# A change to a kernel

A Trainium2 kernel in raw Bass. Each change is traced through the code before it is run; then its result is given, and at the end why.

## The inputs

From the reference program:

~~~python
kernel_name = 'mk_cond_seq_d1_seqx_r2_8215a7'
~~~

The reference program's inputs, by name, type and shape:

~~~text
x: float32 [4, 1024, 512]
cond_1024: float32 [4, 512]
L0_cond_g1: float32 [1]
L0_cond_g2: float32 [1]
L0_cond_gq: float32 [1]
L0_cond_gk: float32 [1]
L0_cond_Wqkv: float32 [1536, 512]
L0_cond_bqkv: float32 [1536]
L0_cond_Wproj: float32 [512, 512]
L0_cond_bproj: float32 [512]
L0_cond_Wfc1: float32 [2048, 512]
L0_cond_bfc1: float32 [2048]
L0_cond_Wfc2: float32 [512, 2048]
L0_cond_bfc2: float32 [512]
L0_cond_Wada: float32 [3072, 512]
L0_cond_bada: float32 [3072]
~~~

## The kernel

This version passes the check below. Parts that the changes do not touch are left out, as marked.

~~~python
from contextlib import ExitStack
import concourse.bass as bass
from concourse import mybir
F32 = mybir.dt.float32
F32R = mybir.dt.float32r
ALU = mybir.AluOpType
ACT = mybir.ActivationFunctionType
P = 128
B, T, D = 4, 1024, 512
H, DH = 16, 32
FF = 4 * D
KT = D // P
HG = P // DH
NG = H // HG
CH = 512
NH = T // CH
NT = T // P
CT = CH // P
NC = B * NH
STEPS = NH * NT
BSTEPS = NG * STEPS
ADDS = NT - 1
NM = FF // P
RING = 3
# ... lines 25 to 30 stand in the diff
UNITS = (("k", 0), ("q", 0), ("k", 1), ("q", 1))
NU = len(UNITS)
BUNITS = NG * NU
def products(*steps):
    return {sum(steps[:u]) + i: (u, i, steps[u]) for u in range(NU) for i in range(steps[u])}
SLOW = [products(4, 4, 4, 4)] * (NG - 2) + [products(3, 3, 3, 3)]
SLOW_END = [{st: u for st, (u, i, steps) in t.items() if i == steps - 1} for t in SLOW]
FAST = {3: ("v", 0), 4: ("v", 1), 5: ("v", 2), 6: ("u", 0), 7: ("u", 1), 8: ("v", 3), 9: ("v", 4),
        10: ("u", 2), 11: ("u", 3), 12: ("v", 5), 13: ("v", 6), 14: ("v", 7)}
FAST_END = {s: x[1] for s, x in FAST.items() if x[0] == "u"}
FAST_V = {s: x[1] for s, x in FAST.items() if x[0] == "v"}
def later(table, steps):
    return {s + steps: x for s, x in table.items()}
def of_batch(slow, tight, fast):
    table = {}
    for g in range(NG):
        after = (slow, tight, fast)[max(0, g - NG + 3)]
        for st, u in later(SLOW_END[g] if g < NG - 1 else FAST_END, after).items():
            table[g * STEPS + st] = (0, g + 1, u) if g < NG - 1 else (1, 0, u)
    return {l % BSTEPS: (ahead - l // BSTEPS, g, u) for l, (ahead, g, u) in table.items()}
RAW, SUM, INV, FIN = of_batch(1, 1, 1), of_batch(3, 2, 2), of_batch(4, 3, 3), of_batch(5, 4, 4)
# ... lines 52 to 58 left out
ROWS, COMPACT, INVERT, INVERTED, SPREAD, OUT = 1, 2, 4, 4, 5, 7
SEEN = HG * CH // P
def full(ap):
    return ap.bitcast(F32)
def build_setup(nc, small, dram, wq_hi, wq_lo):
    with ExitStack() as ctx:
        def sb(name, shape, dt=F32):
            return ctx.enter_context(nc.sbuf_tensor(name, shape, dt))
        def sem(name):
            return ctx.enter_context(nc.semaphore(name))
# ... lines 69 to 71 left out
        ada = sb("ada", [B, NA * CH])
        bada = sb("bada_rows", [B, NA * CH])
        cT = sb("cT", [P, KT, B])
        ce = sb("c_exp", [P, KT, B])
        cs = sb("c_sigmoid", [P, KT, B])
        silu = small["silu"][:].rearrange("p (k b) -> p k b", k=KT)
# ... lines 78 to 85 left out
        high, low, gain_chain, zeroed, masks = sem("high"), sem("low"), sem("gain_chain"), sem("zeroed"), sem("masks")
        block = ctx.enter_context(nc.Block())
        @block.sync
        def _(sp):
            sp.dma_start(cT[:], dram["cT"].rearrange("(k p) b -> p k b", p=P)).then_inc(c_in, 16)
            for n, g in enumerate(("g1", "g2", "gq", "gk")):
                sp.dma_start(gains[:, n:n + 1], dram[g].rearrange("(a n) -> a n", a=1).broadcast_to([P, 1])).then_inc(gain_in, 16)
            sp.dma_start(bada[:], dram["bada"][0:NA * CH].rearrange("(a n) -> a n", a=1).broadcast_to([B, NA * CH])).then_inc(bias_in, 16)
            for n in range(NA):
                sp.dma_start(wada[:, :, n * CH:(n + 1) * CH],
                             dram["wadaT"][:, n * CH:(n + 1) * CH].rearrange("(k p) n -> p k n", p=P)).then_inc(wada_in[n], 16)
            sp.wait_ge(ada_out, NA)
            sp.dma_start(dram["ada_b"], ada[:]).then_inc(ada_stored, 16)
            sp.wait_ge(ada_stored, 16)
        @block.gpsimd
        def _(pool):
            ident, bones = small["ident"], small["head_ones"]
            pool.memset(ident[:], 0.0).then_inc(zeroed, 1)
            pool.memset(bones[:], 0.0).then_inc(zeroed, 1)
# ... lines 105 to 116 stand in the diff
            def load(n):
                act.dma_start(wstage[:, :, n * D:(n + 1) * D],
                              dram["wqkvT"][:, n * D:(n + 1) * D].rearrange("(k p) n -> p k n", p=P)).then_inc(wqkv_in[n], 16)
            load(0)
            act.preload_act_table_set("natural_log_exp_and_others")
            act.wait_ge(c_in, 16)
            nc.scalar.activation(ce[:], cT[:], ACT.Exp, scale=-1.0).then_inc(exp_c, 1)
            act.wait_ge(wada_in[0], 16)
            load(1)
            load(2)
            for n in range(3):
                s = slice(n * D, (n + 1) * D)
                act.wait_ge(wqkv_in[n], 16)
                nc.scalar.activation(wq_hi[:, :, s], wstage[:, :, s], ACT.Copy).then_inc(high, 1)
        @block.tensor
        def _(pe):
            pe.wait_ge(silu_c, 1)
            for n in range(NA):
                pe.wait_ge(wada_in[n], 16)
                for k in range(KT):
                    mm = nc.tensor.matmul(pa[n][0:B, :], silu[:, k, :], wada[:, k, n * CH:(n + 1) * CH],
# ... lines 138 to 140 left out
        def _(dve):
            dve.wait_ge(exp_c, 1)
            nc.vector.tensor_scalar(ce[:], ce[:], 1.0, None, ALU.add).then_inc(sig_c, 1)
# ... lines 144 to 146 left out
            nc.vector.tensor_tensor(silu, cT[:], cs[:], ALU.mult).then_inc(silu_c, 1)
            dve.wait_ge(gain_in, 64)
            nc.vector.tensor_scalar(small["x_gain"][:], gains[:, 0:1], float(D) ** 0.5, None, ALU.mult).then_inc(gain_chain, 1)
            nc.vector.tensor_scalar(small["y_gain"][:], gains[:, 1:2], float(D) ** 0.5, None, ALU.mult).then_inc(gain_chain, 1)
            nc.vector.tensor_scalar(small["s_gain"][:], gains[:, 2:3], gains[:, 3:4], float(DH) ** 0.5,
                                    ALU.mult, ALU.mult).then_inc(gain_chain, 1)
            dve.wait_ge(gain_chain, 3)
            nc.vector.tensor_scalar(tmp[:, 0:1], small["s_gain"][:], -1.0, None, ALU.mult).then_inc(gain_chain, 1)
            dve.wait_ge(gain_chain, 4)
            nc.vector.tensor_tensor(tmp[:, 1:2], tmp[:, 0:1], small["s_gain"][:], ALU.max).then_inc(gain_chain, 1)
            dve.wait_ge(gain_chain, 5)
            nc.vector.tensor_scalar(tmp[:, 2:3], tmp[:, 1:2], -1.0, SAFE, ALU.mult, ALU.add).then_inc(gain_chain, 1)
            dve.wait_ge(gain_chain, 6)
            nc.vector.tensor_scalar(small["shift"][:], tmp[:, 2:3], 0.0, None, ALU.min).then_inc(gain_chain, 1)
            for n in range(3):
                s = slice(n * D, (n + 1) * D)
# ... lines 163 to 165 left out
            for n in range(NA):
                dve.wait_ge(ada_mm, n + 1)
                s = slice(n * CH, (n + 1) * CH)
                nc.vector.tensor_tensor(ada[:, s], pa[n][0:B, :], bada[:, s], ALU.add).then_inc(ada_out, 1)
def build_attention(nc, small, dram, wq_hi, wq_lo):
    with ExitStack() as ctx:
        def sb(name, shape, dt=F32):
            return ctx.enter_context(nc.sbuf_tensor(name, shape, dt))
        def sem(name):
            return ctx.enter_context(nc.semaphore(name))
# ... lines 176 to 179 left out
        k_stack = [sb(f"k_stack{s}", [P, HG, T], F32R) for s in range(2)]
        q_stack = [sb(f"q_stack{h}", [P, HG, CH], F32R) for h in range(NH)]
        probs = [sb(f"probs{s}", [P, HG, CH]) for s in range(RING)]
        sums = sb("sums", [P, HG, CH])
        raw = [sb(f"raw{s}", [P, CH]) for s in range(2)]
        squares = sb("squares", [P, CH])
        norms = sb("norms", [P, CH])
# ... lines 187 to 197 left out
        x_sq = sb("x_sq", [P, NT])
        x_sqc = sb("x_sqc", [P, NT])
        x_inv = sb("x_inv", [P, NT])
        scores = [ctx.enter_context(nc.psum_tensor(f"scores{p}", [P, 2, CH], F32)) for p in range(2)]
        pv = [ctx.enter_context(nc.psum_tensor(f"pv{h}", [P, CH], F32)) for h in range(NH)]
        gemm = ctx.enter_context(nc.psum_tensor("gemm", [P, CH], F32))
        aux = ctx.enter_context(nc.psum_tensor("aux", [P, CH], F32))
        ada_w = [t[:] for t in probs] + [sums[:]]
        ada_rows = [slice(i * DH, i * DH + B) for i in range(NA_LATER)]
        silu = small["silu"][:].rearrange("p (k b) -> p k b", k=KT)
        ada_w_in = [sem(f"ada_w_in{i}") for i in range(NA_LATER)]
        ada_bias_in, ada_mm, ada_made, ada_stored = sem("ada_bias_in"), sem("ada_mm_later"), sem("ada_made"), sem("ada_stored_later")
        ADA_LOAD = {3 + 2 * i: i for i in range(NA_LATER)}
        ADA_MM, ADA_MADE, ADA_STORED = 12, 13, 14
        const_in = sem("const_in")
        mod_in, mod_ready = sem("mod_in"), sem("mod_ready")
        x_in = [sem(f"x_in{s}") for s in range(XS)]
        stat, stat_clamped, inv_done, x_normed = sem("stat"), sem("stat_clamped"), sem("inv_done"), sem("x_normed")
# ... lines 216 to 227 stand in the diff
        block = ctx.enter_context(nc.Block())
        def unit_no(b, g, u):
            return b * BUNITS + g * NU + u
        def half_no(b, g, h):
            return b * (NG * NH) + g * NH + h
        def step_no(b, g, st):
            return b * BSTEPS + g * STEPS + st
        def spread_no(b, hh):
            return b * (NG * NH - 1) + hh
# ... lines 237 to 246 stand in the diff
            ahead, group, u = stage.get(g * STEPS + st, (None, None, None)) if st < STEPS else (None, None, None)
            if ahead is None or (ahead == 1 and not more) or (ahead == 0 and alone):
                return None
            return b + ahead, group, u
        def tile_at(table_fast, b, g, st, more):
            at = st - (NG - 1 - g) * STEPS
            return (b + 1, table_fast[at]) if more and at in table_fast else None
        def stages(attend, b_of_loop):
            for st in range(min(FAST_STAT), STEPS + 1):
                attend(-1, NG - 1, st, True, alone=True)
            with b_of_loop(0, B - 1) as b:
                for g in range(NG):
                    for st in range(STEPS):
                        attend(b, g, st, True)
                attend(b, NG - 1, STEPS, True)
            for g in range(NG):
                for st in range(STEPS):
                    attend(B - 1, g, st, False)
            attend(B - 1, NG - 1, STEPS, False)
        @block.sync
        def _(sp):
# ... lines 268 to 270 left out
            def step(b, g, st, more, alone=False):
                fin = unit_at(FIN, b, g, st, more, alone)
                t = tile_at(FAST_STAT, b, g, st, more)
                if (alone and st == min(FAST_STAT)) or (more and g == NG - 2 and st == STEPS - NT):
# ... lines 275 to 285 left out
                hh = None if alone else ended_at(g, st, OUT)
                if hh is not None:
                    store_o(b, hh)
                if fin:
                    fb, fg, u = fin
                    which, half = UNITS[u]
                    n = unit_no(fb, fg, u)
# ... lines 293 to 296 left out
                    src = scratch.rearrange("c (h d) n -> c d h n", h=HG)
                    if which == "k":
                        dst, got = k_stack[fg % 2][:, :, half * CH:(half + 1) * CH], k_in[fg % 2][half]
                        first_step = (fb * NG + fg - 1) * STEPS
                        if alone:
                            first_step = 0
                    else:
                        dst, got = q_stack[half], q_in[half]
                        if not alone:
                            sp.wait_ge(qk_mm, 2 * ((fb * NG + fg - 1) * STEPS + (half + 1) * NT))
                    if which == "k" and not alone:
                        sp.wait_ge(qk_mm, 2 * first_step)
                    for a in range(2):
                        for c in range(2):
                            r = slice((2 * a + c) * DH, (2 * a + c + 1) * DH)
                            part = a if which == "k" else c
                            sp.dma_start(full(dst[r]), src[part]).then_inc(got, 16)
                if not alone and st == STEPS:
                    store_o(b, NG * NH - 1)
                if alone and st == ADA_STORED:
                    sp.wait_ge(ada_made, NA_LATER)
                    for i, r in enumerate(ada_rows):
                        for h in range(NH):
                            sp.dma_start(dram["ada_c"].rearrange("(b h) n -> b h n", h=NH)[:, h, i * CH:(i + 1) * CH], o_out[r, :]).then_inc(ada_stored, 16)
            def store_o(b, hh):
                sp.wait_ge(o_done, b * NG * NH + hh + 1)
                sp.dma_start(dram["heads_out"][b * NH + hh % NH, (hh // NH) * P:(hh // NH + 1) * P, :], o_out[:]).then_inc(o_stored, 16)
            stages(step, sp.Fori)
            sp.wait_ge(o_stored, 16 * B * NG * NH)
            sp.wait_ge(ada_stored, 16 * NA_LATER * NH)
        @block.tensor
        def _(pe):
            def qk(b, g, st, p):
# ... lines 330 to 337 left out
                if st > 0 or g > 0:
                    pe.wait_ge(exp_done, 2 * (n - 1) + p + 1)
                else:
                    pe.wait_ge(exp_done, 2 * BSTEPS * b)
                for i in range(2):
                    h = 2 * p + i
                    mm = nc.tensor.matmul(scores[p][:, i, :], k_stack[s][:, h, j * P:(j + 1) * P], q_stack[half][:, h, :],
                                          start=True, stop=True)
                mm.then_inc(qk_mm, 1)
            def weigh(b, l):
                g, st = l // STEPS, l % STEPS
                half, j = st // NT, st % NT
                n = b * BSTEPS + l
                pe.wait_ge(exp_done, 2 * n + 2)
                if g == 0 and half == 0:
                    pe.wait_ge(v_copied, b * NT + j + 1)
                if j == 0:
                    pe.wait_ge(o_done, b * NG * NH + max(0, g * NH + half - NH + 1))
                for h in range(HG):
                    mm = nc.tensor.matmul(pv[half][h * DH:(h + 1) * DH, :], v_now[:, j, (g * HG + h) * DH:(g * HG + h + 1) * DH],
# ... lines 358 to 365 stand in the diff
                mm.then_inc(rs_mm, 1)
            def aux_wait(waits):
                for s, v in waits:
                    pe.wait_ge(s, v)
            def aux_before(b, g, st, more, alone, kind):
                first = g * STEPS + st + (kind == "turn")
                coming = [(l // BSTEPS + SUM[l % BSTEPS][0], *SUM[l % BSTEPS][1:]) for l in range(first, first + BSTEPS)
                          if l % BSTEPS in SUM]
# ... lines 374 to 380 stand in the diff
                    ended = sum(1 for m in range(NT + ROWS, l + 1, NT) if m < l or kind != "rows")
                    done.append((rows_moved, b * NG * NH + ended))
                return done
            def gemm_free(b, g, st):
                fast = g == NG - 1
                if fast:
                    pe.wait_ge(v_moved, (b + 1) * NT + sum(1 for s in FAST_V if s < st))
                    pe.wait_ge(raw_done, unit_no(b + 1, 0, 0) + sum(1 for s in FAST_END if s < st))
                else:
                    pe.wait_ge(v_moved, (b + 1) * NT)
                    pe.wait_ge(raw_done, unit_no(b, g + 1, SLOW[g][st][0]))
            def unit_products(b, g, u, lo, hi):
                which, half = UNITS[u]
                at = (0 if which == "q" else D) + g * P
                c = slice(half * CH, (half + 1) * CH)
                terms = [(w, h, k) for k in range(KT) for w, h in ((wq_hi, h_hi), (wq_hi, h_lo), (wq_lo, h_hi))]
                for n in range(lo, hi):
                    w, h, k = terms[n]
# ... lines 399 to 401 left out
            def v_products(t, lo, hi):
                c = slice(t * P, (t + 1) * P)
# ... lines 404 to 409 left out
            def fill(b, g, st, more, part, alone):
# ... lines 411 to 430 left out
                if part == 1:
                    un = unit_at(SUM, b, g, st, more, alone)
                    if un:
                        pe.wait_ge(sq_done, unit_no(*un) + 1)
                        aux_wait(aux_before(b, g, st, more, alone, "squares"))
                        nc.tensor.matmul(aux[:], small["head_ones"][:], squares[:], start=True, stop=True).then_inc(ss_mm, 1)
                    t = tile_at(FAST_TURN, b, g, st, more)
                    if t:
                        pe.wait_ge(x_normed, t[0] * NT + t[1] + 1)
                        aux_wait(aux_before(b, g, st, more, alone, "turn"))
                        for k in range(KT):
                            mm = nc.tensor.transpose(aux[:, k * P:(k + 1) * P], xt[t[1] % XS][:, k * P:(k + 1) * P], small["ident"][:])
                        mm.then_inc(turned, 1)
            def step(b, g, st, more, alone=False):
                l = g * STEPS + st
                if alone:
# ... lines 447 to 455 left out
                    if st == STEPS:
                        pe.wait_ge(ada_made, NA_LATER)
                    return
                if st == STEPS:
                    weigh(b, l - 1)
                    row_sums(b, NG * NH - 1, aux_before(b, g, st, more, False, "rows"))
                    return
                qk(b, g, st, 0)
                fill(b, g, st, more, 0, False)
                qk(b, g, st, 1)
                if l > NT and l % NT == ROWS:
                    row_sums(b, l // NT - 1, aux_before(b, g, st, more, False, "rows"))
                fill(b, g, st, more, 1, False)
                if l > 0:
                    weigh(b, l - 1)
            stages(step, pe.Fori)
        @block.scalar
        def _(act):
            act.preload_act_table_set("natural_log_exp_and_others")
            def step(b, g, st, more, alone=False):
                l = g * STEPS + st
                if alone and st in ADA_LOAD:
                    i = ADA_LOAD[st]
                    cols = slice((NA_NOW + i) * CH, (NA_NOW + i + 1) * CH)
                    act.dma_start(ada_w[i], dram["wadaT"][:, cols].rearrange("(k p) n -> p k n", p=P)).then_inc(ada_w_in[i], 16)
# ... lines 481 to 486 stand in the diff
                    nc.scalar.activation(h_hi[:, :, t[1] * P:(t[1] + 1) * P], h_full[:], ACT.Copy).then_inc(hi_done, 1)
                for p in range(2):
                    if not alone and st < STEPS:
# ... lines 490 to 502 stand in the diff
                hh = None if alone else ended_at(g, st, ROWS)
                if hh is not None:
                    n = b * NG * NH + hh
                    act.wait_ge(rs_mm, n + 1)
                    act.wait_ge(o_done, n)
                    nc.scalar.activation(inverse[:], aux[:], ACT.Copy).then_inc(rows_moved, 1)
                    act.wait_ge(rows_moved, n + 1)
                    act.dma_start(dram["rows"], inverse[0:P:DH, :]).then_inc(rows_stored, 16)
                hh = None if alone else ended_at(g, st, COMPACT)
                if hh is not None:
                    act.wait_ge(rows_stored, 16 * (spread_no(b, hh) + 1))
                    act.dma_start(compact[:], dram["rows"].rearrange("h (r n) -> (h r) n", n=SEEN)).then_inc(compact_in, 16)
                hh = None if alone else ended_at(g, st, INVERTED)
                if hh is not None:
                    act.wait_ge(inverted, spread_no(b, hh) + 1)
                    act.dma_start(dram["inverse"].rearrange("h (r n) -> (h r) n", n=SEEN), compact[:]).then_inc(inverse_stored, 16)
                hh = None if alone else ended_at(g, st, SPREAD)
                if hh is not None:
                    act.wait_ge(inverse_stored, 16 * (spread_no(b, hh) + 1))
                    for h in range(HG):
                        act.dma_start(inverse[h * DH:(h + 1) * DH, :], dram["inverse"][h:h + 1, :].broadcast_to([DH, CH])).then_inc(inverse_in, 16)
# ... lines 524 to 587 stand in the diff
                    dve.wait_ge(ada_stored, 16 * NA_LATER * NH)
                if hh < NG * NH - 1:
                    dve.wait_ge(inverse_in, 16 * HG * (spread_no(b, hh) + 1))
                else:
                    dve.wait_ge(rs_mm, n + 1)
                    dve.wait_ge(o_done, n)
                    nc.vector.reciprocal(inverse[:], aux[:]).then_inc(rows_moved, 1)
                    dve.wait_ge(rows_moved, n + 1)
                dve.wait_ge(pv_mm, b * BSTEPS + (hh + 1) * NT)
                dve.wait_ge(o_stored, 16 * n)
                nc.vector.tensor_tensor(o_out[:], pv[hh % NH][:], inverse[:], ALU.mult).then_inc(o_done, 1)
            def invert(b, hh):
                dve.wait_ge(compact_in, 16 * (spread_no(b, hh) + 1))
                nc.vector.reciprocal(compact[:], compact[:]).then_inc(inverted, 1)
            def raw_out(un, alone):
                n = unit_no(*un)
                which, _ = UNITS[un[2]]
                col = (0 if which == "q" else NG) + un[1]
                dve.wait_ge(unit_mm, n + 1)
                if not alone or un[2] >= 2:
                    dve.wait_ge(part_lo, n - 1)
                nc.vector.tensor_scalar(raw[un[2] % 2][:], gemm[:], qk_bias[:, col:col + 1], None, ALU.add).then_inc(raw_done, 1)
            def v_out(b, t):
# ... lines 611 to 614 left out
                nc.vector.tensor_tensor(v_next[:, t, :], gemm[:], v_bias[:], ALU.add).then_inc(v_moved, 1)
            def statistics(b, t):
                n = b * NT + t
                dve.wait_ge(x_in[t % XS], 16 * (b * len(range(t % XS, NT, XS)) + t // XS + 1))
                dve.wait_ge(stat_clamped, n)
                nc.vector.tensor_tensor_reduce(unused[:], xt[t % XS][:], xt[t % XS][:], 1.0, 0.0, ALU.mult, ALU.add,
                                               x_sq[:, t:t + 1]).then_inc(stat, 1)
                dve.wait_ge(stat, n + 1)
                nc.vector.tensor_scalar(x_sqc[:, t:t + 1], x_sq[:, t:t + 1], EPS2, None, ALU.max).then_inc(stat_clamped, 1)
            def normalise(b, t):
                dve.wait_ge(inv_done, b * NT + t + 1)
                nc.vector.tensor_scalar(xt[t % XS][:], xt[t % XS][:], x_inv[:, t:t + 1], small["x_gain"][:],
                                        ALU.mult, ALU.mult).then_inc(x_normed, 1)
            def h_out(b, t):
                n = b * NT + t
                if t == 0:
                    dve.wait_ge(mod_in, 16 * (b + 1))
                    dve.wait_ge(h_moved, n)
                    nc.vector.tensor_scalar(scale1[:], mod[:, KT:2 * KT], 1.0, None, ALU.add).then_inc(mod_ready, 1)
                dve.wait_ge(turned, n + 1)
                dve.wait_ge(mod_ready, b + 1)
                dve.wait_ge(lo_done, n)
                for k in range(KT):
# ... lines 638 to 647 stand in the diff
                nc.vector.scalar_tensor_tensor(r[:], norms[:], 1.0 / EPS2 ** 0.5, r[:], ALU.min, ALU.mult).then_inc(normed, 1)
                dve.wait_ge(normed, n + 1)
                dve.wait_ge(parts_stored, 16 * n)
                gain = small["s_gain"][:] if UNITS[un[2]][0] == "q" else 1.0
                nc.vector.tensor_scalar(parts[:, 0, :], r[:], gain, None, ALU.mult).then_inc(part_hi, 1)
                dve.wait_ge(part_hi, n + 1)
                nc.vector.scalar_tensor_tensor(parts[:, 1, :], r[:], gain, full(parts[:, 0, :]), ALU.mult, ALU.subtract).then_inc(part_lo, 1)
            def step(b, g, st, more, alone=False):
                l = g * STEPS + st
                if not alone and l < NT - AHEAD:
                    take_v(b, l + AHEAD)
                raw_u = unit_at(RAW, b, g, st, more, alone)
                sum_u = unit_at(INV, b, g, st, more, alone)
                fin_u = unit_at(FIN, b, g, st, more, alone)
                fin_first = fin_u and raw_u and (raw_u[2] - fin_u[2]) % 2 == 0
                fin_second = fin_u and sum_u and not fin_first
                if fin_first:
                    make_parts(fin_u)
                if raw_u:
                    raw_out(raw_u, alone)
                t = tile_at(FAST_VOUT, b, g, st, more)
                if t:
                    v_out(*t)
                t = tile_at(FAST_TURN, b, g, st, more)
                if t:
                    normalise(*t)
                if fin_second:
                    make_parts(fin_u)
                if not alone and ended_at(g, st, OUT) is not None:
# ... lines 677 to 684 stand in the diff
                if t:
                    h_out(*t)
                t = tile_at(FAST_STAT, b, g, st, more)
                if t:
                    statistics(*t)
                if fin_u and not fin_first and not fin_second:
                    make_parts(fin_u)
                if alone and st == ADA_MADE:
                    dve.wait_ge(ada_mm, 1)
                    dve.wait_ge(ada_bias_in, 16 * NA_LATER)
                    for r in ada_rows:
                        nc.vector.tensor_tensor(o_out[r, :], scores[0][r, 0, :], inverse[r, :], ALU.add).then_inc(ada_made, 1)
                if st == STEPS and more:
                    dve.wait_ge(pv_mm, (b + 1) * BSTEPS)
                    for j in range(AHEAD):
                        take_v(b + 1, j)
                if not alone and st == STEPS:
                    output(b, NG * NH - 1)
# ... lines 703 to 706 left out
def build_mlp(nc, small, dram):
    with ExitStack() as ctx:
        def sb(name, shape, dt=F32):
            return ctx.enter_context(nc.sbuf_tensor(name, shape, dt))
        def sem(name):
            return ctx.enter_context(nc.semaphore(name))
# ... lines 713 to 718 left out
        heads = [sb(f"heads{s}", [P, KT, P]) for s in range(2)]
# ... lines 720 to 733 left out
        heads_first = [heads[0][:], heads[1][:]] + [a.rearrange("p (k n) -> p k n", k=KT) for a in (act_full[0], act_full[1])]
# ... lines 735 to 757 left out
        pieces = [(wp, slice(None), k) for k in range(KT)]
# ... lines 759 to 765 left out
        before = [max([k for k in range(n) if slot[k] == slot[n]], default=None) for n in range(NW)]
# ... lines 767 to 779 left out
        def turn_bank(c, t, k):
            if isinstance(c, int) and c == 0:
# ... lines 782 to 806 left out
        def _(sp):
            def load_heads(c, t, tile, signal):
                sp.dma_start(tile, dram["heads_out"][c, :, t * P:(t + 1) * P].rearrange("(k p) n -> p k n", p=P)).then_inc(signal, 16)
            def load_x(c, t, tile, signal):
                sp.dma_start(tile, dram["x"].rearrange("b (h n) d -> (b h) n d", h=NH)[c, t * P:(t + 1) * P, :]).then_inc(signal, 16)
# ... lines 812 to 826 left out
            def prepare(c, m):
# ... lines 828 to 832 left out
                if m + 1 in SPLIT:
                    t = SPLIT[m + 1]
                    sp.wait_ge(heads_lo, CT * c + max(0, t - 1))
                    load_heads(c, t, heads[t % 2][:], heads_in[t % 2])
# ... lines 837 to 843 left out
            def finish(c, t):
                sp.wait_ge(out_done, CT * c + t + 1)
                sp.dma_start(dram["out"].rearrange("b (h n) d -> (b h) n d", h=NH)[c, t * P:(t + 1) * P, :],
# ... lines 847 to 851 left out
        def _(act):
# ... lines 853 to 881 left out
            def turn_tile(c, t):
                act.wait_ge(up_mm, NM * c)
                if isinstance(c, int) and c == 0:
# ... lines 885 to 888 left out
                    for k in range(KT // 2, KT):
                        mv = nc.scalar.activation(z_full[t % 2][:, k, :], turn_bank(c, t, k)[:, k * P:(k + 1) * P], ACT.Identity,
                                                  scale=scale1[:, k:k + 1], bias=mod[:, k:k + 1])
# ... lines 892 to 895 left out
            def mlp(c, m):
                n = NM * c + m
                more_weights = late(m) if isinstance(c, int) and c == 0 else ()
# ... lines 899 to 905 left out
                nc.scalar.activation(act_full[m % 2][:], up[m % 2][:], ACT.Gelu_apprx_tanh, bias=f1_bias[:, m:m + 1]).then_inc(gelu_done, 1)
# ... lines 907 to 916 left out
        def _(pool):
            def first():
                gated = y_next[:, CT - 1, :]
                for t in range(CT):
                    r = slice(t * P, (t + 1) * P)
                    pool.wait_ge(heads_hi, t + 1)
                    nc.gpsimd.tensor_tensor(z[1][:, :, r], heads_first[t], full(z[0][:, :, r]), ALU.subtract).then_inc(heads_lo, 1)
                    if t == 0:
                        pool.wait_ge(p_bias_in, 16)
                        pool.wait_ge(gate1_in, 16)
                        nc.gpsimd.tensor_tensor(gated, gate1[:], p_bias[:], ALU.mult).then_inc(proj_bias_gated, 1)
                        pool.wait_ge(proj_bias_gated, 1)
                    pool.wait_ge(x_first_in[t], 16)
                    nc.gpsimd.tensor_tensor(x_first[t], x_first[t], gated, ALU.add).then_inc(x_biased, 1)
# ... lines 931 to 934 left out
            def prepare(c, m):
                if m == NORM:
                    pool.wait_ge(y_clamped, c + 1)
                    nc.gpsimd.tensor_tensor(y_inv[:], y_sqc[:], small["minus_half"][:, 0:CT], ALU.pow).then_inc(y_inverse, 1)
            def turn_tile(c, t):
                r = slice(t * P, (t + 1) * P)
                pool.wait_ge(z_hi, CT * c + t + 1)
                nc.gpsimd.tensor_tensor(z[1][:, :, r], z_full[t % 2][:], full(z[0][:, :, r]), ALU.subtract).then_inc(z_lo, 1)
            def mlp(c, m):
                if m == BIAS:
                    pool.wait_ge(gate2_in, 16 * (c + 1))
                    nc.gpsimd.tensor_tensor(gated_bias[:], gate2[:], f2_bias[:], ALU.mult).then_inc(bias_gated, 1)
                if BIAS < m <= BIAS + CT:
# ... lines 948 to 950 left out
                    nc.gpsimd.tensor_tensor(y[:, t, :], y[:, t, :], gated_bias[:], ALU.add).then_inc(y_biased, 1)
# ... lines 952 to 955 left out
        def _(pe):
# ... lines 957 to 967 left out
            def turn_tile(c, t):
                pe.wait_ge(y_normed, CT * c + t + 1)
                if not (isinstance(c, int) and c == 0):
                    pe.wait_ge(z_moved, CT * c + t)
                for k in range(KT):
                    mm = nc.tensor.transpose(turn_bank(c, t, k)[:, k * P:(k + 1) * P], y_norm[t % 2][:, k * P:(k + 1) * P], small["ident"][:])
                mm.then_inc(turned, 1)
            def down(c, m, tiles):
# ... lines 976 to 978 left out
                for t in tiles:
# ... lines 980 to 986 left out
                    elif t == CT - 1:
# ... lines 988 to 1020 left out
            for t in range(CT):
                r = slice(t * P, (t + 1) * P)
# ... lines 1023 to 1037 left out
        def _(dve):
# ... lines 1039 to 1042 left out
            def make_y(c, t):
# ... lines 1044 to 1047 left out
                nc.vector.tensor_tensor(yt, proj[:], p_bias[:], ALU.add).then_inc(proj_moved, 1)
# ... lines 1049 to 1051 left out
                nc.vector.tensor_tensor(yt, yt, gate1[:], ALU.mult).then_inc(y_gated, 1)
                dve.wait_ge(y_gated, n + 1 - CT)
                dve.wait_ge(x_in, 16 * (n + 1 - CT))
                nc.vector.tensor_tensor(yt, yt, x_tile[:], ALU.add).then_inc(y_done, 1)
                square(c, t)
            def square(c, t):
# ... lines 1058 to 1062 left out
                nc.vector.tensor_tensor_reduce(y_norm[t % 2][:], yt, yt, 1.0, 0.0, ALU.mult, ALU.add, y_sq[:, t:t + 1]).then_inc(y_stat, 1)
            def prepare(c, m):
                if m in SPLIT:
# ... lines 1066 to 1069 left out
                    nc.vector.tensor_copy(heads_parts[:, 0, :, :], heads[t % 2][:]).then_inc(heads_hi, 1)
                    dve.wait_ge(heads_hi, n + 1)
                    nc.vector.tensor_tensor(heads_parts[:, 1, :, :], heads[t % 2][:], full(heads_parts[:, 0, :, :]), ALU.subtract).then_inc(heads_lo, 1)
# ... lines 1073 to 1076 left out
            def clamp(c):
# ... lines 1078 to 1080 left out
                nc.vector.tensor_scalar(y_sqc[:], y_sq[:], EPS2, None, ALU.max).then_inc(y_clamped, 1)
                dve.wait_ge(mod_in, 16 * (c + 1))
                nc.vector.tensor_scalar(scale1[:], mod[:, KT:2 * KT], 1.0, None, ALU.add).then_inc(mod_ready, 1)
            def normalise(c, t):
                nc.vector.tensor_scalar(y_norm[t % 2][:], y_next[:, t, :], y_inv[:, t:t + 1], small["y_gain"][:],
                                        ALU.mult, ALU.mult).then_inc(y_normed, 1)
            def turn_tile(c, t):
# ... lines 1088 to 1097 left out
                for k in range(KT // 2 if isinstance(c, int) and c == 0 else KT):
                    mv = nc.vector.tensor_scalar(z_full[t % 2][:, k, :], turn_bank(c, t, k)[:, k * P:(k + 1) * P], scale1[:, k:k + 1], mod[:, k:k + 1],
                                                 ALU.mult, ALU.add)
# ... lines 1101 to 1104 left out
            def mlp(c, m):
                if isinstance(c, int) and c == 0:
                    for n in late(m):
                        split_low(n)
            def first():
# ... lines 1110 to 1112 left out
                for t in range(CT):
                    dve.wait_ge(x_biased, t + 1)
                    dve.wait_ge(proj_mm, t + 1)
                    nc.vector.tensor_tensor(y_next[:, t, :], acc[t][:], gate1[:], ALU.mult).then_inc(proj_moved, 1)
                    dve.wait_ge(proj_moved, t + 1)
                    nc.vector.tensor_tensor(y_next[:, t, :], y_next[:, t, :], x_first[t], ALU.add).then_inc(y_done, 1)
# ... lines 1119 to 1128 left out
            def finish(c, t):
# ... lines 1130 to 1132 left out
                dve.wait_ge(out_stored[t % 2], 16 * (CT // 2 * c + t // 2))
                if t == 0:
                    dve.wait_ge(gate2_in, 16 * (c + 1))
                    dve.wait_ge(y_biased, CT * (c + 1))
                nc.vector.tensor_tensor(r[:], acc[t][:], gate2[:], ALU.mult).then_inc(acc_moved, 1)
                dve.wait_ge(acc_moved, n + 1)
                nc.vector.tensor_tensor(r[:], r[:], y[:, t, :], ALU.add).then_inc(out_done, 1)
                if t == CT - 1 and not (isinstance(c, int) and c == NC - 1):
                    take_over(c)
            chunks(first, prepare, turn_tile, mlp, finish, dve.Fori)
def program(nc, x, cT, wadaT, bada, wqkvT, bqkv, bqkT, wprojT, bproj, wfc1T, bfc1T, wfc2T, bfc2, g1, g2, gq, gk, out):
    dram = dict(x=x, cT=cT, wadaT=wadaT, bada=bada, wqkvT=wqkvT, bqkv=bqkv, bqkT=bqkT, wprojT=wprojT, bproj=bproj,
                wfc1T=wfc1T, bfc1T=bfc1T, wfc2T=wfc2T, bfc2=bfc2, g1=g1, g2=g2, gq=gq, gk=gk, out=out)
    dram["ada_b"] = nc.dram_tensor("ada_b", [B, NA_NOW * CH], F32, kind="Internal").ap()
    dram["ada_c"] = nc.dram_tensor("ada_c", [NC, NA_LATER * CH], F32, kind="Internal").ap()
    dram["parts"] = nc.dram_tensor("parts_scratch", [NU, 2, P, CH], F32, kind="Internal").ap()
    dram["rows"] = nc.dram_tensor("rows_scratch", [HG, CH], F32, kind="Internal").ap()
    dram["inverse"] = nc.dram_tensor("inverse_scratch", [HG, CH], F32, kind="Internal").ap()
# ... lines 1151 to 1157 stand in the diff
            wq_hi = weights.enter_context(nc.sbuf_tensor("wqkv_hi", [P, KT, 3 * D], F32R))
            wq_lo = weights.enter_context(nc.sbuf_tensor("wqkv_lo", [P, KT, 3 * D], F32R))
            build_setup(nc, small, dram, wq_hi, wq_lo)
            build_attention(nc, small, dram, wq_hi, wq_lo)
        build_mlp(nc, small, dram)
def kernel(x, cond_1024, L0_cond_g1, L0_cond_g2, L0_cond_gq, L0_cond_gk, L0_cond_Wqkv, L0_cond_bqkv, L0_cond_Wproj,
           L0_cond_bproj, L0_cond_Wfc1, L0_cond_bfc1, L0_cond_Wfc2, L0_cond_bfc2, L0_cond_Wada, L0_cond_bada):
    import numpy as np
    import concourse.bacc as bacc
    from concourse.bass_utils import run_bass_kernel_spmd
    def turned(a):
        return np.ascontiguousarray(np.asarray(a).T)
    bqkv = np.ascontiguousarray(L0_cond_bqkv)
    arrays = {
        "x": np.ascontiguousarray(x), "cT": turned(cond_1024), "wadaT": turned(L0_cond_Wada),
        "bada": np.ascontiguousarray(L0_cond_bada), "wqkvT": turned(L0_cond_Wqkv), "bqkv": bqkv,
        "bqkT": turned(bqkv[:2 * D].reshape(2 * NG, P)), "wprojT": turned(L0_cond_Wproj),
        "bproj": np.ascontiguousarray(L0_cond_bproj), "wfc1T": turned(L0_cond_Wfc1),
# ... lines 1176 to 1181 left out
    args.append(nc.dram_tensor("out", (B, T, D), F32, kind="ExternalOutput").ap())
# ... lines 1183 to 1185 left out
~~~

## The check

Each version is built for the chip and then run in the instruction-level simulator with its race detector on. The run must end, and the outputs must be finite and agree with the reference within bounds. A version can fail by a data race, a semaphore race, a deadlock, NaN or inf, wrong values, a read of memory that it has not written, or a refusal by the build. The simulator fills memory that was never written with NaN and refuses most reads of bytes that still belong to an earlier tile.

## Change 1, to the kernel above

~~~diff
--- before.py
+++ after.py
@@ -25,6 +25,7 @@
 EPS2 = 1e-24
 LN_SCALE = 2.0 ** 16
 LN_BIAS = 8 * 0.6931471805599453
+LN_FLOOR = 1e-9 * EPS2 * LN_SCALE
 NA_NOW = 2 * D // CH
 NA_LATER = 6 * D // CH - NA_NOW
 SAFE = 64.0
@@ -105,12 +106,13 @@
             pool.memset(small["ones"][:], 1.0).then_inc(masks, 1)
             pool.memset(small["minus_half"][:], -0.5).then_inc(masks, 1)
             pool.memset(small["ln_bias"][:], LN_BIAS).then_inc(masks, 1)
+            pool.memset(small["ln_floor"][:], LN_FLOOR).then_inc(masks, 1)
             pool.wait_ge(zeroed, 2)
             pool.affine_select(out=ident[:], in_=ident[:], compare_op=ALU.not_equal, fill=1.0, base=0,
                                pattern=[[-1, P]], channel_multiplier=1).then_inc(masks, 1)
             for h in range(HG):
                 r = slice(h * DH, (h + 1) * DH)
-                pool.wait_ge(masks, 4 + h)
+                pool.wait_ge(masks, 5 + h)
                 pool.memset(bones[r, r], 1.0).then_inc(masks, 1)
         @block.scalar
         def _(act):
@@ -216,12 +218,12 @@
         turned, h_moved, hi_done, lo_done = sem("turned"), sem("h_moved"), sem("hi_done"), sem("lo_done")
         v_mm, v_moved, v_copied = sem("v_mm"), sem("v_moved"), sem("v_copied")
         unit_mm, raw_done, sq_done = sem("unit_mm"), sem("raw_done"), sem("sq_done")
-        ss_mm, ss_moved, ln_done, norm_done = sem("ss_mm"), sem("ss_moved"), sem("ln_done"), sem("norm_done")
+        ss_mm, ln_done, norm_done = sem("ss_mm"), sem("ln_done"), sem("norm_done")
         normed, part_hi, part_lo, parts_stored = sem("normed"), sem("part_hi"), sem("part_lo"), sem("parts_stored")
         k_in = [[sem(f"k_in{s}_{h}") for h in range(NH)] for s in range(2)]
         q_in = [sem(f"q_in{h}") for h in range(NH)]
         qk_mm, exp_done, pv_mm = sem("qk_mm"), sem("exp_done"), sem("pv_mm")
-        add_v, add_p = sem("add_v"), sem("add_p")
+        added = sem("added")
         rs_mm, rows_moved, o_done, o_stored = sem("rs_mm"), sem("rows_moved"), sem("o_done"), sem("o_stored")
         rows_stored, compact_in, inverted = sem("rows_stored"), sem("compact_in"), sem("inverted")
         inverse_stored, inverse_in = sem("inverse_stored"), sem("inverse_in")
@@ -237,10 +239,6 @@
         def ended_at(g, st, steps):
             l = g * STEPS + st - steps
             return l // NT - 1 if l >= NT and l % NT == 0 and (st < STEPS or steps >= NT) else None
-        def heads_of(engine, b, l):
-            last = isinstance(b, int) and b == B - 1 and l // STEPS == NG - 1
-            split = 3 if last else 2
-            return slice(0, split) if engine == "vector" else slice(split, HG)
         def adds_before(l):
             return ADDS * (l // NT) + max(1, l % NT)
         def unit_at(stage, b, g, st, more, alone):
@@ -358,8 +356,7 @@
                                           probs[l % RING][:, h, :], start=(j == 0), stop=(j == NT - 1))
                 mm.then_inc(pv_mm, 1)
             def row_sums(b, hh, waits):
-                pe.wait_ge(add_v, (b * NG * NH + hh + 1) * ADDS)
-                pe.wait_ge(add_p, (b * NG * NH + hh + 1) * ADDS)
+                pe.wait_ge(added, (b * NG * NH + hh + 1) * ADDS)
                 aux_wait(waits)
                 for h in range(HG):
                     mm = nc.tensor.matmul(aux[h * DH:(h + 1) * DH, :], small["ones"][:], sums[:, h, :], start=True, stop=True)
@@ -374,7 +371,7 @@
                 ahead, group, u = [x for x in coming if not (alone and x[0] == 0)][0]
                 if not more and ahead > 0:
                     group, u = 0, 0
-                done = [(ss_moved, unit_no(b + ahead, group, u))]
+                done = [(ln_done, unit_no(b + ahead, group, u))]
                 done.append((h_moved, (b + 1) * NT + (sum(1 for s in FAST_TURN if s < st) if more and g == NG - 1 else 0)))
                 if not alone:
                     l = g * STEPS + st
@@ -481,6 +478,12 @@
                     act.dma_start(inverse[ada_rows[i], :], dram["bada"][cols].rearrange("(a n) -> a n", a=1).broadcast_to([B, CH])).then_inc(ada_bias_in, 16)
                 if alone and st == STEPS:
                     act.wait_ge(ada_made, NA_LATER)
+                un = unit_at(INV, b, g, st, more, alone)
+                if un:
+                    n = unit_no(*un)
+                    act.wait_ge(ss_mm, n + 1)
+                    act.wait_ge(normed, n)
+                    nc.scalar.activation(norms[:], aux[:], ACT.Ln, scale=LN_SCALE, bias=small["ln_floor"][:]).then_inc(ln_done, 1)
                 t = tile_at(FAST_SPLIT, b, g, st, more)
                 if t:
                     act.wait_ge(h_moved, t[0] * NT + t[1] + 1)
@@ -490,13 +493,10 @@
                         if l >= RING:
                             if p == 0:
                                 act.wait_ge(pv_mm, b * BSTEPS + l - RING + 1)
-                                act.wait_ge(add_v, b * NG * NH * ADDS + adds_before(l - RING))
-                            else:
-                                act.wait_ge(add_p, b * NG * NH * ADDS + adds_before(l - RING))
-                        elif l == 0:
+                                act.wait_ge(added, b * NG * NH * ADDS + adds_before(l - RING))
+                        elif l == 0 and p == 0:
                             act.wait_ge(pv_mm, b * BSTEPS)
-                            act.wait_ge(add_v, b * NG * NH * ADDS)
-                            act.wait_ge(add_p, b * NG * NH * ADDS)
+                            act.wait_ge(added, b * NG * NH * ADDS)
                         act.wait_ge(qk_mm, 2 * step_no(b, g, st) + p + 1)
                         nc.scalar.activation(probs[l % RING][:, 2 * p:2 * p + 2, :], scores[p][:], ACT.Exp,
                                              bias=small["shift"][:]).then_inc(exp_done, 1)
@@ -524,64 +524,44 @@
                 un = unit_at(INV, b, g, st, more, alone)
                 if un:
                     n = unit_no(*un)
-                    act.wait_ge(ss_moved, n + 1)
-                    nc.scalar.activation(norms[:], norms[:], ACT.Ln, scale=LN_SCALE).then_inc(ln_done, 1)
                     act.wait_ge(ln_done, n + 1)
                     nc.scalar.activation(norms[:], norms[:], ACT.Exp, scale=-0.5, bias=small["ln_bias"][:]).then_inc(norm_done, 1)
+                un = unit_at(RAW, b, g, st, more, alone)
+                if un:
+                    n = unit_no(*un)
+                    act.wait_ge(raw_done, n + 1)
+                    act.wait_ge(ss_mm, n)
+                    nc.scalar.activation(squares[:], raw[un[2] % 2][:], ACT.Square).then_inc(sq_done, 1)
             stages(step, act.Fori)
         @block.gpsimd
         def _(pool):
-            def add(b, l):
-                j = l % NT
-                heads = heads_of("gpsimd", b, l)
-                hh = b * NG * NH + l // NT
-                if j == 0:
-                    return
-                pool.wait_ge(exp_done, 2 * (b * BSTEPS + l) + 2)
-                if j == 1:
-                    pool.wait_ge(rs_mm, hh)
-                    a = probs[(l - 1) % RING][:, heads, :]
-                else:
-                    pool.wait_ge(add_p, hh * ADDS + j - 1)
-                    a = sums[:, heads, :]
-                nc.gpsimd.tensor_tensor(sums[:, heads, :], a, probs[l % RING][:, heads, :], ALU.add).then_inc(add_p, 1)
             def step(b, g, st, more, alone=False):
-                l = g * STEPS + st
                 t = tile_at(FAST_SPLIT, b, g, st, more)
                 if t:
                     c = slice(t[1] * P, (t[1] + 1) * P)
                     pool.wait_ge(hi_done, t[0] * NT + t[1] + 1)
                     nc.gpsimd.tensor_tensor(h_lo[:, :, c], h_full[:], full(h_hi[:, :, c]), ALU.subtract).then_inc(lo_done, 1)
-                if not alone and l > 0:
-                    add(b, l - 1)
                 t = tile_at(FAST_STAT, b, g, st, more)
                 if t:
                     n, k = t[0] * NT + t[1], t[1]
                     pool.wait_ge(stat_clamped, n + 1)
                     nc.gpsimd.tensor_tensor(x_inv[:, k:k + 1], x_sqc[:, k:k + 1], small["minus_half"][:, 0:1], ALU.pow).then_inc(inv_done, 1)
-                un = unit_at(RAW, b, g, st, more, alone)
-                if un:
-                    n, r = unit_no(*un), raw[un[2] % 2]
-                    pool.wait_ge(raw_done, n + 1)
-                    pool.wait_ge(ss_mm, n)
-                    nc.gpsimd.tensor_tensor(squares[:], r[:], r[:], ALU.mult).then_inc(sq_done, 1)
             stages(step, pool.Fori)
         @block.vector
         def _(dve):
             def add(b, l):
                 j = l % NT
-                heads = heads_of("vector", b, l)
                 hh = b * NG * NH + l // NT
                 if j == 0:
                     return
-                dve.wait_ge(exp_done, 2 * (b * BSTEPS + l) + (heads.stop + 1) // 2)
+                dve.wait_ge(exp_done, 2 * (b * BSTEPS + l) + 2)
                 if j == 1:
                     dve.wait_ge(rs_mm, hh)
-                    a = probs[(l - 1) % RING][:, heads, :]
+                    a = probs[(l - 1) % RING]
                 else:
-                    dve.wait_ge(add_v, hh * ADDS + j - 1)
-                    a = sums[:, heads, :]
-                nc.vector.tensor_tensor(sums[:, heads, :], a, probs[l % RING][:, heads, :], ALU.add).then_inc(add_v, 1)
+                    dve.wait_ge(added, hh * ADDS + j - 1)
+                    a = sums
+                nc.vector.tensor_tensor(sums[:], a[:], probs[l % RING][:], ALU.add).then_inc(added, 1)
             def output(b, hh):
                 n = b * NG * NH + hh
                 if hh == 0:
@@ -638,10 +618,6 @@
                     mv = nc.vector.tensor_scalar(h_full[:, k, :], aux[:, k * P:(k + 1) * P], scale1[:, k:k + 1],
                                                  mod[:, k:k + 1], ALU.mult, ALU.add)
                 mv.then_inc(h_moved, 1)
-            def sums_out(un):
-                dve.wait_ge(ss_mm, unit_no(*un) + 1)
-                dve.wait_ge(normed, unit_no(*un))
-                nc.vector.tensor_scalar(norms[:], aux[:], EPS2, None, ALU.max).then_inc(ss_moved, 1)
             def make_parts(un):
                 n, r = unit_no(*un), raw[un[2] % 2]
                 dve.wait_ge(norm_done, n + 1)
@@ -677,8 +653,6 @@
                     output(b, ended_at(g, st, OUT))
                 if not alone and ended_at(g, st, INVERT) is not None:
                     invert(b, ended_at(g, st, INVERT))
-                if sum_u:
-                    sums_out(sum_u)
                 if not alone and l > 0:
                     add(b, l - 1)
                 t = tile_at(FAST_HOUT, b, g, st, more)
@@ -1151,7 +1125,7 @@
     dram["heads_out"] = nc.dram_tensor("heads_out", [NC, D, CH], F32, kind="Internal").ap()
     with ExitStack() as ctx:
         small = {}
-        for name, cols in (("ident", P), ("head_ones", P), ("ones", DH), ("minus_half", CT), ("ln_bias", 1), ("shift", 1),
+        for name, cols in (("ident", P), ("head_ones", P), ("ones", DH), ("minus_half", CT), ("ln_bias", 1), ("ln_floor", 1), ("shift", 1),
                            ("silu", KT * B), ("x_gain", 1), ("y_gain", 1), ("s_gain", 1)):
             small[name] = ctx.enter_context(nc.sbuf_tensor(name, [P, cols], F32))
         with ExitStack() as weights:
~~~

### Trace

1. The hunks in order:
- Constant `LN_FLOOR` is added.
- Setup adds a Pool memset of `small["ln_floor"]`, and the `masks` waits move from `4 + h` to `5 + h`.
- `ss_moved` is dropped; `add_v` and `add_p` become `added`.
- `heads_of` goes.
- `row_sums` waits on `added`.
- `aux_before` names `ln_done` where it named `ss_moved`.
- The scalar queue takes Ln straight from `aux` at the head of the INV step.
- Its probs waits use `added`, at p=0 only.
- Exp of `norms` stays at the step's tail, and Square into `squares` joins it there.
- Pool loses its adds and its squares.
- The DVE adds all four heads and loses `sums_out`.
- `ln_floor` is declared, `[P, 1]`.

2. Setup. The increments before the head blocks are ones, minus_half, ln_bias and ln_floor (4) plus the affine_select (5). The old wait of 4 counted three memsets and the select, so 5 keeps the meaning. The last trip, h=3, waits 8 = 5+3. `ln_floor` is written by Pool in the setup block and read in the attention block; so is `ln_bias`, under the same `masks` scheme, and each block is its own `nc.Block()`. Four bytes per partition is negligible.

3. Value of the Ln. LN_FLOOR = 1e-9 · 1e-24 · 65536 ≈ 6.6e-29, a normal fp32. Does a zero sum give inf? ln(6.6e-29) ≈ -65, and Exp with scale -0.5 and bias 8·ln 2 gives about 3.2e16, finite. `make_parts` then takes `1.0 / EPS2 ** 0.5, r[:], ALU.min, ALU.mult`, so the factor is cut at 1e12, as the former max did. For ordinary sums the floor vanishes. The Trainium skill's ScalarE page gives func(scale·in + bias) with a `[128,1]` pointer bias allowed, and its PSUM page lets ScalarE read PSUM in fp32. Square on ScalarE is legal; if its table set differed, a table load would cost only time.

4. `aux` ownership. The PE writes `squares` sums, turns and row sums into `aux`, each after `aux_wait`. With `(ln_done, unit_no(...))`, unit n's write waits for n Lns, so the Ln of n-1 has finished reading. A turn in the same step uses `first` = step+1 and so waits for this step's own Ln. `h_moved` and `rows_moved` remain. No PE write overlaps the scalar read, and the DVE reads `aux` only after `turned` or `rs_mm`, which themselves follow `ln_done`.

5. `norms`. Ln of unit n waits `normed >= n`, so make_parts of n-1 has consumed `norms`. Exp waits `ln_done >= n+1`, which covers the read after write on one queue. make_parts waits `norm_done`. Unit 0 waits for 0.

6. `squares` and `raw`. Square waits `raw_done >= n+1` and `ss_mm >= n`, so the PE has read the old squares. make_parts rewrites raw in place only after `norm_done`, which follows Ln, `ss_mm` and `sq_done`; the Square's read is done. raw_out of n waits `part_lo >= n-1`, which frees the two-deep buffer.

7. `probs` and `sums`. At l>=3 the p=0 exp waits `adds_before(l-3)`; the p=1 exp follows it on the same queue, so one wait covers both halves. For l=3, adds_before(0)=1: the first add, which reads slots 0 and 1. For l=10, adds_before(7)=7, all of the first half. For l=63, adds_before(60) = 7·7+4 = 53, its own add. At l=0 of batch b, `added >= b·56` and the pv count cover all three slots, so l=1 and 2 need no more. On the DVE, j=1 waits `rs_mm >= hh` and later adds wait `hh*ADDS + j - 1`, so the in-place sum is ordered. `row_sums` waits `(…+1)*ADDS` = 7 per half, and there are exactly 7 adds. `exp_done` of 2(l)+2 covers all four heads.
The first-batch loads into `probs` and `sums` through `ada_w` end before `ada_made`, which the scalar queue awaits at alone STEPS; the first DVE add follows an exp after that.

8. Deadlock, slow groups. Ends fall at 3, 7, 11, 15: RAW at 4, SUM 6, INV 7, FIN 8 for u0. Scalar step 4 ends waiting for raw_done, which the DVE issues early in step 4 from products of PE step 3. PE step 6 needs `sq_done` from scalar step 4. Scalar step 7 starts with `ss_mm` from PE step 6. No back edge. At step 4 the scalar also waits `inverted`; DVE's raw_out comes before `invert`, and neither needs the scalar's later work.
Tight group: ends 2, 5, 8, 11, RAW 3, SUM 4, INV 5, FIN 6. Square ends scalar step 3, before PE step 4's tail. The crossing from group 1 u3 (SUM l=34, INV 35, FIN 36) to group 2 u0 (RAW 35, SUM 36, INV 37) holds too.

9. Deadlock, fast group. u0: RAW 7, SUM 8, INV 9, FIN 10. u1: RAW 8, SUM 9, INV 10, FIN 11. Does the scalar's Ln at the head of step 10 close a cycle? It needs `ss_mm` of u1 (PE step 9, after qk 9) and `normed` of u0, which the DVE gives in step 10 as `fin_second`, still chosen because `sum_u` remains. That make_parts needs `norm_done` of u0, from the tail of scalar step 9. Ahead of it in DVE step 10 stands v_out, which rests on earlier stages.
A turn at PE step 9 would wait for that Ln; both qk of step 9 and the squares matmul precede it, so scalar step 9 can finish. At step 9 the scalar also copies row sums: `row_sums` stands before fill part 1 and waits Ln of u0, already issued at the head of step 9.

10. The transpose pipe. The offsets of FAST_TURN, FAST_HOUT and FAST_SPLIT are left out. A turn in SUM step s formerly waited for `sums_out` in DVE step s+1, ahead of `h_out` there; so h_out for it can stand no earlier than s+1. The new Ln stands at the head of scalar step s+1, ahead of the split there. A split in scalar step s on an h_out of DVE step s+1 would already have stalled behind `add`, which wants the exp of step s. So the printed order adds no cycle.

11. Removed Pool work. Its remaining instructions keep their own waits: `hi_done` for `h_lo`, `stat_clamped` for the power. h_out still waits `lo_done`. No printed line uses `ss_moved`, `add_v`, `add_p` or `heads_of` any more.

12. Weighing: the riskiest new access is the scalar queue's Ln reading the `aux` bank in place of the DVE. `ss_mm` orders it before and `ln_done` in `aux_before` after. The chief remaining doubt is a stall in the fast group, where step 10's order of make_parts, Ln and turn closes. The forecast is a pass.

Verdict before the run: it passes the check (chance of passing: 87 in 100).

### Result

The version passed the check. It also gave the right result on a Trainium2 chip.

## Why change 1 passed

A near version deadlocked:

~~~text
DeadlockException: Deadlock detected!
simulate(): machine quiescent with 6 timeline(s) still parked — deadlock:
  Core 0: PE waits for ACT, ACT waits for PE.
  The program has branches, so an instruction said to be still to come may never run.
  Core 0: PE is stuck at I-2705 (EventSemaphore, just before kernel.py:362): ln_done (Sem148) is 16 and must be >= 17. ACT I-4181 (Activation, kernel.py:523) adds 1 on each pass of its loop, and ACT is stuck in that loop at I-5255; 27 more instructions would add to it.
[cut]
~~~

From that version to this one:

~~~diff
--- before.py
+++ after.py
@@ -479,4 +479,10 @@
                 if alone and st == STEPS:
                     act.wait_ge(ada_made, NA_LATER)
+                un = unit_at(INV, b, g, st, more, alone)
+                if un:
+                    n = unit_no(*un)
+                    act.wait_ge(ss_mm, n + 1)
+                    act.wait_ge(normed, n)
+                    nc.scalar.activation(norms[:], aux[:], ACT.Ln, scale=LN_SCALE, bias=small["ln_floor"][:]).then_inc(ln_done, 1)
                 t = tile_at(FAST_SPLIT, b, g, st, more)
                 if t:
@@ -519,7 +525,4 @@
                 if un:
                     n = unit_no(*un)
-                    act.wait_ge(ss_mm, n + 1)
-                    act.wait_ge(normed, n)
-                    nc.scalar.activation(norms[:], aux[:], ACT.Ln, scale=LN_SCALE, bias=small["ln_floor"][:]).then_inc(ln_done, 1)
                     act.wait_ge(ln_done, n + 1)
                     nc.scalar.activation(norms[:], norms[:], ACT.Exp, scale=-0.5, bias=small["ln_bias"][:]).then_inc(norm_done, 1)
~~~

The tightest place is step 9 of the last head group. `FAST_END` ends u0 at step 6 and u1 at step 7, and the fast offsets are SUM 2 and INV 3, so step 9 holds the Ln of the next batch's u0 and the sum of its u1. It is also l = 57, where `l % NT == ROWS` makes the PE issue `row_sums`.

There `aux_before` starts at l = 57, finds u1's SUM and returns `(ln_done, unit_no(...))`. For batch 0 that is unit 17, so the row sums need the Ln of unit 16. ACT's row copy in the same step waits `act.wait_ge(rs_mm, n + 1)`.

In this version the `act.wait_ge(ss_mm, n + 1)` … `ACT.Ln` block stands at the head of the step, ahead of that copy. Its input comes from PE step 8 and, for u0, no `normed` of this step is needed.

The near version put those lines at the tail, behind the copy: the PE waited for the Ln, ACT for the row sums. The message fits: `ln_done` "is 16 and must be >= 17". The ACT wait it parks on is not printed; likely `rs_mm`. The rule comes from the code's waits and each queue's order. The chip gave the right result; the near version on a chip: not run.

The trace in hindsight. The forecast was right, and step 9 decided it: "`row_sums` stands before fill part 1 and waits Ln of u0, already issued at the head of step 9." That is exactly the edge the near version lost. The recount agrees: u0 INV 9, u1 SUM 9, wait of 17 for batch 0; the slow and tight groups have no INV at step 1 or 9 where the row sums need that same Ln. One step overreaches: step 10's stall behind `add` does not hold for s = 8, where DVE step 9 calls `add(b, 56)`, whose `j` is 0 and which returns before any wait, nor in the `alone` pass, which calls no `add`. Step 10 also rested on left-out offsets (FAST_TURN, FAST_HOUT, FAST_SPLIT); the pass settles that doubt for this build. Step 12 named the `aux` read and DVE step 10 as chief risks and passed over the row-sum edge that step 9 had closed.

To carry over. When the evacuation of a shared PSUM bank moves to a queue that also evacuates other results from that bank, check each step where both occur: the read that the producer needs first must be issued ahead of the read that waits for that producer.
